# A change to a kernel

A Trainium2 kernel in raw Bass. Each change is traced through the code before it is run; then its result is given, and at the end why.

## The inputs

From the reference program:

~~~python
kernel_name = 'mk_xattn_seq_d1_seqx_r8_e6c2ed'
_drawn_inputs = setup_inputs
def setup_inputs(seed: int=0):
    np.random.seed(seed)
    _w = jnp.asarray
    def _rec_inputs():
        import jax
        import jax.numpy as jnp
        _rk = jax.random.key(seed)
        x = -0.0002928 + 1 * jax.random.normal(jax.random.fold_in(_rk, 1), (16, 100, 128), jnp.float32)
        _lenS = 100 - jax.random.randint(jax.random.fold_in(_rk, 7), (16,), 0, max(1, 100 // 4) + 1, jnp.int32)
        _lenS2 = 1444 - jax.random.randint(jax.random.fold_in(_rk, 8), (16,), 0, max(1, 1444 // 4) + 1, jnp.int32)
        _ctx_1024P = jax.random.normal(jax.random.fold_in(_rk, 11), (16, 16, 128), jnp.float32)
        _ctx_1024c = jax.random.dirichlet(jax.random.fold_in(_rk, 511), 0.3 * jnp.ones((16,), jnp.float32), (16, 1444))
        _ctx_1024t = jnp.einsum('bsk,bkd->bsd', _ctx_1024c, _ctx_1024P)
        _ctx_1024t = _ctx_1024t * jax.lax.rsqrt(jnp.mean(jnp.square(_ctx_1024t)) + 1e-12) * 0.953939
        ctx_1024 = -1.39393e-06 + 0.999914 * (_ctx_1024t + 0.3 * jax.random.normal(jax.random.fold_in(_rk, 611), (16, 1444, 128), jnp.float32))
        return (x, ctx_1024)
    x, ctx_1024 = _rec_inputs()
    def _L0_xattn_setup():
        import jax, jax.numpy as jnp
        import numpy as np
        B, L, D_E = (2, 256, 128)
        H, D_Q = (16, 64)
        EPS = 1e-05
        key = jax.random.key(seed)
        ks = jax.random.split(key, 12)
        s_in = 1.0 / np.sqrt(D_E)
        s_mid = 1.0 / np.sqrt(H * D_Q)
        return {'pre_q': jax.random.normal(ks[0], (B, L, D_E), jnp.float32), 'pre_k': jax.random.normal(ks[1], (B, L, D_E), jnp.float32), 'Wq': jax.random.normal(ks[2], (D_E, H * D_Q), jnp.float32) * s_in, 'bq': jnp.zeros((H * D_Q,), jnp.float32), 'Wk': jax.random.normal(ks[3], (D_E, H * D_Q), jnp.float32) * s_in, 'bk': jnp.zeros((H * D_Q,), jnp.float32), 'Wv': jax.random.normal(ks[4], (D_E, H * D_Q), jnp.float32) * s_in, 'bv': jnp.zeros((H * D_Q,), jnp.float32), 'Wo': jax.random.normal(ks[5], (H * D_Q, D_E), jnp.float32) * s_mid, 'bo': jnp.zeros((D_E,), jnp.float32), 'gamma': jnp.ones((D_E,), jnp.float32), 'beta': jnp.zeros((D_E,), jnp.float32)}
    _L0_xattn_all = _L0_xattn_setup()
    _L0_xattn_in = {k: v for k, v in _L0_xattn_all.items() if k in ('Wq', 'bq', 'Wk', 'bk', 'Wv', 'bv', 'Wo', 'bo', 'gamma', 'beta')}
    del _L0_xattn_all
    return {'x': x, 'ctx_1024': ctx_1024, 'L0_xattn_Wq': _L0_xattn_in['Wq'], 'L0_xattn_bq': _L0_xattn_in['bq'], 'L0_xattn_Wk': _L0_xattn_in['Wk'], 'L0_xattn_bk': _L0_xattn_in['bk'], 'L0_xattn_Wv': _L0_xattn_in['Wv'], 'L0_xattn_bv': _L0_xattn_in['bv'], 'L0_xattn_Wo': _L0_xattn_in['Wo'], 'L0_xattn_bo': _L0_xattn_in['bo'], 'L0_xattn_gamma': _L0_xattn_in['gamma'], 'L0_xattn_beta': _L0_xattn_in['beta']}
def setup_inputs(seed=0):
    import zlib
    import numpy as np
    out = dict(_drawn_inputs(seed))
    spreads = {'L0_xattn_bq': (0.0, 0.417),
     'L0_xattn_bk': (0.0, 0.8),
     'L0_xattn_bv': (0.0, 0.1),
     'L0_xattn_bo': (0.0, 0.1),
     'L0_xattn_gamma': (1.0, 0.2),
     'L0_xattn_beta': (0.0, 0.1)}
    factors = {}
    for name, (base, spread) in spreads.items():
        noise = np.random.default_rng([zlib.crc32(name.encode()), seed]).standard_normal(out[name].shape)
        drawn = base * np.exp(spread * noise) if base else spread * noise
        out[name] = jnp.asarray(drawn.astype(out[name].dtype))
    for name, factor in factors.items():
        out[name] = (out[name] * factor).astype(out[name].dtype)
    return out
~~~

## The kernel

This version passes the check below. Parts that the changes do not touch are left out, as marked.

~~~python
from contextlib import ExitStack
import concourse.bass as bass
from concourse import mybir
ALU = mybir.AluOpType
ACT = mybir.ActivationFunctionType
AX = mybir.AxisListType
F32 = mybir.dt.float32
F16 = mybir.dt.float16
# ... lines 9 to 15 stand in the diff
C_LEAST = 1e-30
NEVER = -1e30
def cross_attention_kernel(nc, x, ctx_in, Wq, bq, Wk, bk, Wv, bv, Wo, bo, gamma, beta, out):
    B, QL, D = x.shape
    KL = ctx_in.shape[1]
    H = Wq.shape[1] // HEAD_DIM
    D_H = H * HEAD_DIM
    PAIRS = H // 2
    ROWS = H * QL
    KT = -(-KL // P)
    KTAIL = KL - (KT - 1) * P
    assert 3 * KTAIL <= P and B % 2 == 0
# ... lines 28 to 38 left out
    TG = 4
    NT = KT // TG
    HG = 4
    NG = H // HG
    XG = 4
    NX = B // XG
    RING = 8
    P32S = 3
    UNSCALES = 4
    SCALE = float(HEAD_DIM) ** -0.5
    G_AT = 1
    G_AT_FIRST = 4
    LOAD_AT = 1
    STORE_AT = 2
# ... lines 53 to 62 stand in the diff
        return first_tile(b) + WHOLE
    def segments(n):
        pair, i = divmod(n, IN_PAIR)
# ... lines 66 to 78 left out
    with ExitStack() as es:
        def sb(name, shape, dt=F32):
            return es.enter_context(nc.sbuf_tensor(name, shape, dt))
        def sem(name):
            return es.enter_context(nc.semaphore(name))
# ... lines 84 to 93 left out
        ident = sb("ident", [P, P])
        early_sb = sb("early_sb", [P, 4, PAIRS, P])
        w_t = [early_sb[:, i] for i in range(3)]
        bv_wide = early_sb[:, 3]
        a16 = early_sb[:, 0:2].rearrange("p i c e -> p (i c e)").bitcast(F16).rearrange(
            "p (h i d) -> p h i d", i=2, d=P)
        x16 = early_sb[:, 2:4].rearrange("p i c e -> p (i c e)").bitcast(F16)[:, 0:2 * B * QL].rearrange(
            "p (b i q) -> p b i q", i=2, q=QL)
        wo_sb = sb("wo_sb", [P, PAIRS, P])
        bv_sb = sb("bv_sb", [P, PAIRS])
        ax_parts = sb("ax_parts", [P, 2, NG])
        ax_max = sb("ax_max", [P, 2])
        ax_top = sb("ax_top", [P, 2])
        ax_un = sb("ax_un", [P, 2])
        ax_scale = sb("ax_scale", [P, 2])
        g_un = sb("g_un", [P, 1])
        rows_sb = sb("rows_sb", [1, 3, P])
# ... lines 111 to 113 left out
        xT = sb("xT", [P, B, QL])
        a_sb = sb("a_sb", [P, H, P])
        m_sb = sb("m_sb", [P, H, P])
        gb_sb = sb("gb_sb", [P, H])
# ... lines 118 to 121 left out
        c_max = sb("c_max", [P, NT + 1])
        c_scaled = sb("c_scaled", [P, KT * D])
        c_top = sb("c_top", [P, 1])
# ... lines 125 to 138 left out
        z = sb("z", [QL, 2, D])
        stats = sb("stats", [QL, 2, 6])
        mv = sb("mv", [QL, 2, 2])
        vpe = sb("vpe", [QL, 2])
        rstd = sb("rstd", [QL, 2])
        mhalf = sb("mhalf", [QL, 1])
        zn = sb("zn", [QL, 2, D])
        zg = sb("zg", [QL, 2, D])
        y = sb("y", [QL, 2, D])
        ps = es.enter_context(nc.psum_tensor("ps", [P, 8, 512], F32))
# ... lines 149 to 158 stand in the diff
        s_zero = sem("key_padding_zeroed")
        s_never = sem("score_padding_set")
        s_bvw = sem("bv_spread")
        s_bqz = sem("bq_pairs_zeroed")
        s_clf = sem("first_context_lo_ready")
        s_gf = sem("first_queries_split")
        s_gb = sem("gb_ready")
        s_fill = sem("prologue_bank_filled")
        s_evd = sem("prologue_bank_emptied_by_vector")
# ... lines 168 to 170 left out
        s_ax = sem("ax_group_max")
        s_axc = sem("ax_partition_max")
        s_axa = sem("ax_max")
        s_axu = sem("ax_unscale_ready")
        s_axs = sem("ax_scale_ready")
        s_16h = sem("ax_hi_ready")
        s_16s = sem("ax_scaled")
# ... lines 178 to 184 stand in the diff
        s_chi = sem("context_hi_ready")
        s_cs = sem("context_scaled")
# ... lines 187 to 192 left out
        s_gv = sem("queries_copied")
        s_part = sem("queries_hi_ready")
        s_gs = sem("queries_split")
# ... lines 196 to 208 left out
        s_z = sem("residual_added")
# ... lines 210 to 212 left out
        s_rd = sem("rstd_ready")
        s_zn = sem("normed_ready")
# ... lines 215 to 236 stand in the diff
        def context_landed(b):
            return 16 * LOADS * (b // 2 + 1)
        def emptied(eng, k):
            if k in BY_VECTOR:
                eng.wait_ge(s_evd, BY_VECTOR.index(k) + 1)
            else:
                eng.wait_ge(s_eva, BY_SCALAR.index(k) + 1)
        def split(bank, n, w):
            return bank[:, 0:n * w].rearrange("p (n w) -> p n w", w=w)
        block = es.enter_context(nc.Block())
        @block.sync
        def _(sp):
            def load_context(b, g):
# ... lines 250 to 252 left out
                sp.dma_start(c_raw[:, par, a:e, :], whole).then_inc(s_c[par], 16)
                if g == NT - 1:
                    tail = ctx_in[b:b + 1, (KT - 1) * P:KL, :].rearrange("o p d -> p o d")
                    for i in range(3):
                        sp.dma_start(c_raw[i * KTAIL:(i + 1) * KTAIL, par, KT - 1:KT, :], tail).then_inc(s_c[par], 16)
            for half in range(2):
                cols = slice(half * D_H // 2, (half + 1) * D_H // 2)
                sp.dma_start(w_raw[0][:, cols], Wq[:, cols]).then_inc(s_w[0][half], 16)
            sp.wait_ge(s_zero, 1)
            for g in range(NT):
                load_context(0, g)
            sp.dma_start(x_sb[:, 0:XG, :], x[0:XG, :, :].rearrange("b q d -> q b d")).then_inc(s_x[0], 16)
            for half in range(2):
                cols = slice(half * D_H // 2, (half + 1) * D_H // 2)
                sp.dma_start(w_raw[2][:, cols], Wv[:, cols]).then_inc(s_w[2][half], 16)
# ... lines 268 to 277 stand in the diff
                if b > 1:
                    sp.wait_ge(s_sc, last_tile(b - 2) + 1)
                sp.dma_start_transpose(ct_hi[:, par, :].rearrange("p (t k) -> p t k", k=P),
                                       c_hi[:, par, :, :].rearrange("p t d -> p (t d)")).then_inc(s_cth[par], 16)
            def transpose_context_lo(b):
                par = b % 2
                if b == 0:
                    sp.wait_ge(s_clf, NT)
                else:
                    sp.wait_ge(s_cl, NT * b)
                if b > 1:
                    sp.wait_ge(s_sc, last_tile(b - 2) + 1)
                sp.dma_start_transpose(ct_lo[:, par, :].rearrange("p (t k) -> p t k", k=P),
                                       c_lo[:, par, :, :].rearrange("p t d -> p (t d)")).then_inc(s_ctl[par], 16)
            def transpose_hi(n):
                par = n % 2
                sp.wait_ge(s_hi, n + 1)
                if n > 1:
                    sp.wait_ge(s_pv, segments_before(n - 1))
                sp.dma_start_transpose(pt_hi[:, par, :, :], p_hi[:, par, 0:(KT - 1) * P]).then_inc(s_th[par], 16)
            def transpose_lo(n):
                par = n % 2
                sp.wait_ge(s_lo, n + 1)
# ... lines 301 to 309 left out
            for n in range(N + 2):
# ... lines 311 to 317 left out
                if LOAD_AT <= r < LOAD_AT + NT and w + 2 < B:
                    if r == LOAD_AT:
                        sp.wait_ge(s_chl, w + 1)
                    load_context(w + 2, r - LOAD_AT)
                if r == CT_HI_AT and w + 1 < B:
                    transpose_context_hi(w + 1)
                if r == CT_LO_AT and w + 1 < B:
# ... lines 325 to 327 left out
            store(B - 2)
            store(B - 1)
            for par in range(2):
                sp.wait_ge(s_out[par], 16 * (B // 2))
# ... lines 332 to 348 stand in the diff
            def project_queries(bank, b, g):
                for c in range(HG):
                    mm = pe.matmul(bank[:, c * QL:(c + 1) * QL], a_sb[:, HG * g + c, :], xT[:, b, :],
                                   start=True, stop=True)
                return mm
            def project_queries_16(bank, b, g):
                for c in range(HG):
                    for a_part, x_part in ((0, 0), (1, 0), (0, 1)):
                        mm = pe.matmul(bank[:, c * QL:(c + 1) * QL], a16[:, HG * g + c, a_part, :], x16[:, b, x_part, :],
                                       start=(a_part + x_part == 0), stop=(x_part == 1))
                return mm
            def project_out(bank, par, heads):
                for h in heads:
                    mm = pe.matmul(bank[0:QL, 0:P], o_t[:, par, h * QL:(h + 1) * QL], m_sb[:, h, :],
                                   start=(h == 0), stop=(h == H - 1), skip_group_check=True)
                return mm
            def transpose_weights(i, half, k):
                bank = take(k)
                pe.wait_ge(s_w[i][half], 16)
                for c in range(4):
                    col = (4 * half + c) * P
                    mm = pe.transpose(bank[:, c * P:(c + 1) * P], w_raw[i][:, col:col + P], ident[:, :])
                mm.then_inc(s_fill, 1)
            def transpose_x(g, k):
                bank = take(k)
                pe.wait_ge(s_x[0 if g == 0 else 1], 16)
                for c in range(XG):
                    mm = pe.transpose(bank[:, c * QL:(c + 1) * QL], x_sb[:, XG * g + c, :], ident[0:QL, 0:QL])
                return mm
            def head_products_by_two(lhs, rhs, g, k):
                even, odd = take(k), take(k + 1)
                for c in range(HG):
                    h = 2 * HG * (g // 2) + 2 * c
                    first = pe.matmul(even[:, c * P:(c + 1) * P], lhs[half_rows(h), h // 2, :],
                                      rhs[half_rows(h), h // 2, :], start=True, stop=True)
                    second = pe.matmul(odd[:, c * P:(c + 1) * P], lhs[half_rows(h + 1), h // 2, :],
                                       rhs[half_rows(h + 1), h // 2, :], start=True, stop=True)
                first.then_inc(s_fill, 1)
                second.then_inc(s_fill, 1)
            def head_products(lhs, rhs, g, k):
                bank = take(k)
                for c, h in enumerate(range(H)[every_other(g)]):
                    mm = pe.matmul(bank[:, c * P:(c + 1) * P], lhs[half_rows(h), h // 2, :],
                                   rhs[half_rows(h), h // 2, :], start=True, stop=True)
                mm.then_inc(s_fill, 1)
            def query_bias(bank):
                pe.wait_ge(s_bq, 32)
                for c in range(PAIRS):
# ... lines 397 to 402 stand in the diff
            for half in range(2):
                for i in range(2):
# ... lines 405 to 424 stand in the diff
                    pe.matmul(bank[:, 0:P], bv_wide[:, c, :], wo_sb[:, c, :], start=(c == 0), stop=False)
                pe.matmul(bank[:, 0:P], ones_row[:, :], rows_sb[:, 0, :], start=False, stop=True)
                pe.matmul(bank[:, P:2 * P], ones_row[:, :], rows_sb[:, 1, :], start=True, stop=True)
# ... lines 428 to 444 stand in the diff
                    if n == first_tile(b):
                        pe.wait_ge(s_cth[b % 2], 16 * (b // 2 + 1))
                    g = (row + rows - 1) // (HG * QL)
                    if b == 0 and g == 0:
                        pe.wait_ge(s_gf, 1)
                    elif row == 0 or g > (row - 1) // (HG * QL):
                        pe.wait_ge(s_gs, NG * b + g)
# ... lines 452 to 455 left out
                for part in range(3):
                    for k in range(3):
                        a, e = KEYW * k, min(KEYW * k + KEYW, KL)
                        for b, row, rows, at in segments(n):
# ... lines 460 to 463 left out
                            mm = pe.matmul(ps[at:at + rows, bank + k, 0:e - a], g, ct, start=(part == 0), stop=(part == 2))
                mm.then_inc(s_sc, 1)
            def weigh(n):
                par = n % 2
                for i, (b, row, rows, at) in enumerate(segments(n)):
# ... lines 469 to 479 left out
                    for t in range(KT):
                        c = c_hi[:, b % 2, t, :] if t < KT - 1 else c_tail[:, b % 2, :]
                        mm = pe.matmul(out_t, c, pt_lo[:, par, t, at:at + rows], start=False, stop=(t == KT - 1))
                    mm.then_inc(s_pv, 1)
# ... lines 484 to 504 stand in the diff
                            pe.wait_ge(s_16, 4)
                        project_queries_16(bank, b, g).then_inc(s_gj, 1)
                g = r - FIN_AT
# ... lines 508 to 514 stand in the diff
                        else:
                            pe.wait_ge(s_z, B - 2)
                        pe.wait_ge(s_ot, SEGS * w)
# ... lines 518 to 536 stand in the diff
                    job(n)
                else:
                    if n == N:
                        pe.wait_ge(s_z, B - 1)
                    pe.wait_ge(s_ot, segments_before(n - LAG))
                    project_out(ps[:, JOB_BANK, :], (B - 1) % 2, range(heads_in(n - LAG - 1) if n > N else 0, heads_in(n - LAG)))
            pe.wait_ge(s_ot, SEGS * B)
            project_out(ps[:, JOB_BANK, :], (B - 1) % 2, range(heads_in(N - 1), H)).then_inc(s_fin, 1)
# ... lines 545 to 564 stand in the diff
            return slice(HG * QL * g, HG * QL * (g + 1))
        def query_group(g):
            return g_raw[:, HG * g:HG * g + HG, :].rearrange("p h q -> p (h q)")
        @block.vector
        def _(dve):
            scaled = lambda o, i, by: dve.tensor_scalar(o, i, by, None, ALU.mult)
            def empty(k):
                empty_prologue(dve, k, s_evd, dve.tensor_copy, scaled)
# ... lines 573 to 575 left out
            dve.memset(ax_parts[:, :, :], 0.0).then_inc(s_axz, 1)
            dve.memset(ones_row[:, :], 1.0).then_inc(s_const, 1)
# ... lines 578 to 590 stand in the diff
                    dve.wait_ge(s_ot, SEGS * (b - UNSCALES + 1))
                un = unscale[:, b % UNSCALES:b % UNSCALES + 1]
                dve.tensor_scalar(un, c_top[:, :], C_LEAST, 1.0 / C_RANGE, ALU.max, ALU.mult).then_inc(s_us, 1)
                dve.wait_ge(s_us, b + 1)
                dve.reciprocal(alpha[:, b % 2:b % 2 + 1], un).then_inc(s_al, 1)
            def copy_queries(b, g, bank):
                heads = slice(HG * g, HG * g + HG)
                by = unscale[:, b % UNSCALES:b % UNSCALES + 1] if b < 3 else g_un_b[:, b % 2:b % 2 + 1]
                return dve.scalar_tensor_tensor(
                    out=g_raw[:, heads, :], in0=split(bank, HG, QL), scalar=by,
# ... lines 601 to 612 stand in the diff
                dve.scalar_tensor_tensor(out=c_lo[:, 0, tiles, :].rearrange("p t d -> p (t d)"),
# ... lines 614 to 621 stand in the diff
                copy_queries(0, g, job_bank(J_G + g)).then_inc(s_evd, 1)
                if g == 1:
                    dve.memset(ps[:, 2, LASTW:KEYW], NEVER).then_inc(s_never, 1)
# ... lines 625 to 637 stand in the diff
                dve.wait_ge(s_axz, 1)
                dve.tensor_reduce(result, data.rearrange("p i d -> p (i d)"), AX.X, ALU.max,
                                  apply_absolute_value=True).then_inc(s_ax, 1)
                if g == 2 * NG - 1:
# ... lines 642 to 654 stand in the diff
                dve.tensor_reduce(nmax[:, n % RING:n % RING + 1], ps[:, bank:bank + 3, 0:KEYW], AX.XY, ALU.max,
                                  negate=True).then_inc(s_nm, 1)
            def row_inverse(n):
                i = n % RING
                dve.wait_ge(s_exp, n + 1)
                dve.tensor_scalar(rsum[:, i:i + 1], psums[:, i:i + 1], 1.0 / P_RANGE, None, ALU.mult).then_inc(s_rs, 1)
                dve.wait_ge(s_rs, n + 1)
                dve.reciprocal(rinv[:, i:i + 1], rsum[:, i:i + 1]).then_inc(s_ri, 1)
            def lo_part(n):
# ... lines 664 to 667 left out
                dve.scalar_tensor_tensor(out=p_lo[:, par, 0:KL], in0=p32[:, n % P32S, 0:KL], scalar=rinv[:, i:i + 1],
                                         in1=p_hi[:, par, 0:KL], op0=ALU.mult, op1=ALU.subtract).then_inc(s_lo, 1)
            def take_queries(b, g):
                dve.wait_ge(s_gj, NG * (b - 1) + g + 1)
                dve.wait_ge(s_gsc, b + 1)
                dve.wait_ge(s_gs, NG * (b - 1) + g)
                copy_queries(b, g, ps[:, JOB_BANK, :]).then_inc(s_gv, 1)
            def take_rows(b):
# ... lines 676 to 680 left out
                dve.tensor_tensor(z[:, par, :], ps[0:QL, JOB_BANK, 0:D], x_sb[:, b, :], ALU.add).then_inc(s_z, 1)
                dve.wait_ge(s_z, b + 1)
# ... lines 683 to 685 left out
            def norm_rows(b):
                par = b % 2
                dve.wait_ge(s_rd, b + 1)
                dve.tensor_scalar(zn[:, par, :], z[:, par, :], mv[:, par, 0:1], rstd[:, par:par + 1], ALU.subtract,
                                  ALU.mult).then_inc(s_zn, 1)
            for n in range(N + 2):
# ... lines 692 to 697 left out
                    row_inverse(n - 1)
                if n >= 2:
# ... lines 700 to 724 stand in the diff
        def _(act):
            for half in range(2):
                cols = slice(half * D_H // 2, (half + 1) * D_H // 2)
                act.dma_start(w_raw[1][:, cols], Wk[:, cols]).then_inc(s_w[1][half], 16)
            act.wait_ge(s_bqz, 1)
            for i in range(2):
                rows = slice(HEAD_DIM * i, HEAD_DIM * i + HEAD_DIM)
                act.dma_start(bq_pairs[rows, :, i:i + 1], bq.rearrange("(c i p o) -> i p c o", i=2, p=HEAD_DIM, o=1)[i],
                              allow_slow_non_contiguous=True).then_inc(s_bq, 16)
            act.wait_ge(s_ident, 1)
            act.activation(table[:, :], ident[:, 0:1], ACT.Exp)
            scaled = lambda o, i, by: act.mul(o, i, by)
            def empty(k):
                empty_prologue(act, k, s_eva, act.copy, scaled)
            def context_hi(b, g):
                if g == 0:
                    act.wait_ge(s_al, b + 1)
                    if b > 1:
                        act.wait_ge(s_pv, SEGS * (b - 1))
# ... lines 744 to 754 stand in the diff
            def exponentials(n):
                i, bank = n % RING, 3 * (n % 2)
# ... lines 757 to 759 left out
                act.activation(p32[:, n % P32S, :].rearrange("p (k w) -> p k w", w=KEYW), ps[:, bank:bank + 3, 0:KEYW],
                               ACT.Exp, bias=nmax[:, i:i + 1], accum_out=psums[:, i:i + 1]).then_inc(s_exp, 1)
            def hi_part(n):
# ... lines 763 to 766 left out
                act.activation(p_hi[:, par, 0:KL], p32[:, n % P32S, 0:KL], ACT.Copy, scale=rinv[:, i:i + 1]).then_inc(s_hi, 1)
# ... lines 768 to 770 left out
                act.activation(p_lo[:, par, KL:KL + 2 * KTAIL].rearrange("p (i k) -> p i k", i=2), tail, ACT.Copy,
                               scale=rinv[:, i:i + 1]).then_inc(s_pt, 1)
            def take_result(n):
                for i, (b, row, rows, at) in enumerate(segments(n)):
# ... lines 775 to 777 left out
                    act.activation(o_t[:, b % 2, row:row + rows], ps[:, O_BANK, at:at + rows], ACT.Copy,
                                   scale=unscale[:, b % UNSCALES:b % UNSCALES + 1]).then_inc(s_ot, 1)
            for n in range(N + LAG):
# ... lines 781 to 786 left out
                if n >= N:
                    continue
# ... lines 789 to 805 stand in the diff
        def _(pool):
            pool.memset(ident[:, :], 0.0).then_inc(s_id0, 1)
            pool.wait_ge(s_id0, 1)
# ... lines 809 to 817 stand in the diff
                if b > 1:
                    pool.wait_ge(s_gv, NG * (b - 2))
                if b > 2:
                    pool.wait_ge(s_axs, 2)
                    pool.tensor_scalar(g_un_b[:, b % 2:b % 2 + 1], g_un[:, :], un, 1.0, ALU.mult, ALU.mult)
                pool.tensor_scalar(gb_b[:, b % 2, :], gb_sb[:, :], un, 1.0, ALU.mult, ALU.mult).then_inc(s_gsc, 1)
            def split_queries(b, g):
                par, cols = b % 2, query_columns(g)
                pool.wait_ge(s_gv, NG * (b - 1) + g + 1)
# ... lines 827 to 829 left out
                pool.wait_ge(s_part, NG * b + g + 1)
                pool.tensor_tensor(g_lo[:, par, cols], query_group(g), g_hi[:, par, cols], ALU.subtract).then_inc(s_gs, 1)
            def context_tail(b):
                par = b % 2
                if b > 1:
                    pool.wait_ge(s_pv, SEGS * (b - 1))
                pool.tensor_copy(c_tail[:, par, :], c_lo[:, par, KT - 1, :]).then_inc(s_tail, 1)
                pool.wait_ge(s_tail, b + 1)
                pool.tensor_copy(c_tail[0:2 * KTAIL, par, :], c_hi[0:2 * KTAIL, par, KT - 1, :]).then_inc(s_chl, 1)
            def context_lo(b):
# ... lines 840 to 850 left out
                pool.wait_ge(s_cl, NT * b)
# ... lines 852 to 858 left out
            def scale_rows(b):
                par = b % 2
                pool.wait_ge(s_zn, b + 1)
                pool.tensor_tensor(zg[:, par, :], zn[:, par, :], rows_b[0:QL, 1, :], ALU.mult).then_inc(s_zg, 1)
# ... lines 863 to 865 left out
                pool.tensor_tensor(y[:, par, :], zg[:, par, :], rows_b[0:QL, 2, :], ALU.add).then_inc(s_y, 1)
            def leave_lo(i, raw, parts, scale):
                n, w = raw.shape[1], raw.shape[2]
                at = c_scaled[:, 0:n * w].rearrange("p (n w) -> p n w", w=w)
                if i:
                    pool.wait_ge(s_16, i)
# ... lines 872 to 890 stand in the diff
                    query_scales(b)
# ... lines 892 to 918 stand in the diff
        'L0_xattn_Wo', 'L0_xattn_bo', 'L0_xattn_gamma', 'L0_xattn_beta']
_OUTS = [((16, 100, 128), 'float32')]
def kernel(**inputs):
# ... lines 922 to 931 left out
    for i, (shape, dtype) in enumerate(_OUTS):
# ... lines 933 to 938 left out
~~~

## The check

Each version is built for the chip and then run in the instruction-level simulator with its race detector on. The run must end, and the outputs must be finite and agree with the reference within bounds. A version can fail by a data race, a semaphore race, a deadlock, NaN or inf, wrong values, a read of memory that it has not written, or a refusal by the build. The simulator fills memory that was never written with NaN and refuses most reads of bytes that still belong to an earlier tile. The race detector takes semaphore waits and drains, with what follows from them, as order. Queue order serves between TensorE's matmuls and transposes, except in the row-tile case below; on another engine it does not order a compute instruction's write after an earlier compute instruction's read, whatever the distance. It also counts as data races, when nothing orders them, two engines on one PSUM bank and 32-partition quadrant, reads included; two matmuls from different row tiles of one tiling mode into one bank and quadrant; and two Pool instructions in which different Q7 cores both read or both write the same 16 partitions, the cores being counted from each operand's start partition. A wait on an engine's compute instruction covers its earlier compute instructions. Most reads of SBUF or PSUM bytes last written under another tensor's name are refused, padding included.

## Change 1, to the kernel above

~~~diff
--- before.py
+++ after.py
@@ -9,7 +9,6 @@
 P = 128
 HEAD_DIM = 64
 EPS = 1e-5
-RMAX = bass.bass_isa.ReduceOp.max
 C_RANGE = 2.0 ** 5
 AX_RANGE = 2.0 ** 14
 P_RANGE = 2.0 ** 14
@@ -53,10 +52,10 @@
     CHI_AT = 5
     FIN_AT = 6
     CMAX_AT = 8
-    CT_HI_AT = 9
-    CT_LO_AT = 10
+    CT_HI_AT = 6
+    CT_LO_AT = 7
     ROWS_AT = 10
-    NORM_AT = 11
+    TOP_AT = 11
     def first_tile(b):
         return IN_PAIR * (b // 2) + MIXED * (b % 2)
     def last_tile(b):
@@ -149,10 +148,14 @@
         O_BANK, JOB_BANK = 6, 7
         s_w = [[sem(f"w_loaded{i}_{half}") for half in range(2)] for i in range(3)]
         s_small = sem("small_loaded")
+        s_wo = sem("wo_loaded")
         s_x = [sem(f"x_loaded{i}") for i in range(2)]
         s_c = [sem(f"context_loaded{i}") for i in range(2)]
         s_bq = sem("bq_loaded")
         s_bvl = sem("bv_loaded")
+        s_top = sem("context_max_spread")
+        s_axt = sem("ax_max_spread")
+        s_ctop = sem("context_max_on_every_partition")
         s_const = sem("constants_set")
         s_id0 = sem("identity_zeroed")
         s_ident = sem("identity_ready")
@@ -178,7 +181,6 @@
         s_16 = sem("ax_split")
         s_am = sem("context_group_max")
         s_cm = sem("context_partition_max")
-        s_ca = sem("context_max")
         s_us = sem("unscale_ready")
         s_al = sem("alpha_ready")
         s_gsc = sem("query_scales_ready")
@@ -215,22 +217,23 @@
         s_zg = sem("gamma_applied")
         s_y = sem("y_ready")
         s_out = [sem(f"stored{i}") for i in range(2)]
-        J_A0, J_X, J_A1 = 4, 6, 7
+        J_A, J_X = 4, 8
         J_G = 9
-        J_V = J_G + NG
-        J_X1 = J_V + 2
-        J_X3 = J_X1 + 2
-        J_R = J_X3 + 1
-        J_M = J_R + 1
-        N_PRO = J_M + NG
-        BY_SCALAR = [1, 3, J_A0 + 1, J_A1 + 1, J_V, J_V + 1, J_X1 + 1, J_M + 1, J_M + 3]
+        J_V0, J_X1, J_V1, J_X2, J_M0, J_X3 = range(J_G + NG, J_G + NG + 6)
+        J_M1, J_M2, J_M3, J_R = range(J_X3 + 1, J_X3 + 5)
+        N_PRO = J_R + 1
+        J_M = (J_M0, J_M1, J_M2, J_M3)
+        BY_SCALAR = [1, 3, J_A + 1, J_A + 2, J_A + 3, J_X, J_V0, J_X1, J_V1, J_M0, J_M1, J_M3]
         BY_VECTOR = [k for k in range(N_PRO) if k not in BY_SCALAR]
-        ONCE = {0: J_V, 1: J_V + 1, 2: J_X1, 3: J_X1 + 1, 8: J_X3, 9: J_R, 10: J_M, 11: J_M + 1, 12: J_M + 2, 17: J_M + 3}
+        ONCE = {0: (J_V0, J_X1), 1: (J_V1, J_X2), 2: (J_M0, J_X3), 8: (J_M1,), 9: (J_M2,), 10: (J_M3,), 17: (J_R,)}
+        FIRST_TOP = 3
+        PARTS_AT = 3
+        AX_AT = 12
+        A16_AT = 13
+        X16_AT = 18
         WARM_UP = 12
         def job_bank(k):
-            return ps[:, k % 8 if k < J_V else O_BANK if k < J_X3 else JOB_BANK, :]
-        def a_group(k):
-            return k - J_A0 if k < J_X else 2 + k - J_A1
+            return ps[:, k % 8 if k < J_V0 else O_BANK if k in (J_V0, J_V1, J_M0) else JOB_BANK, :]
         def every_other(g):
             first = g // 2 * 2 * HG + g % 2
             return slice(first, first + 2 * HG - 1, 2)
@@ -268,10 +271,6 @@
             for g in range(NT):
                 load_context(1, g)
             sp.dma_start(x_sb[:, XG:B, :], x[XG:B, :, :].rearrange("b q d -> q b d")).then_inc(s_x[1], 16)
-            sp.dma_start(wo_sb[:, :, :], Wo.rearrange("(c p) o -> p c o", p=P)).then_inc(s_small, 16)
-            sp.dma_start(bv_sb[:, :], bv.rearrange("(c p) -> p c", p=P), allow_slow_non_contiguous=True).then_inc(s_bvl, 16)
-            for i, r in enumerate((bo, gamma, beta)):
-                sp.dma_start(rows_sb[:, i, :], r.rearrange("(o d) -> o d", o=1)).then_inc(s_small, 16)
             def transpose_context_hi(b):
                 par = b % 2
                 sp.wait_ge(s_chi, NT * (b + 1))
@@ -332,17 +331,9 @@
         @block.tensor
         def _(pe):
             def take(k):
-                if k >= J_X3:
-                    if k == J_X3:
-                        pe.wait_ge(s_gv, NG)
-                    elif k == J_M + 3:
-                        pe.wait_ge(s_gv, 2 * NG)
-                    else:
-                        emptied(pe, k - 1)
-                elif k > J_V:
-                    emptied(pe, k - 1)
-                elif 8 <= k < J_V:
-                    emptied(pe, k - 8)
+                if k >= 8:
+                    emptied(pe, {J_V0: J_A + 2, J_X1: J_A + 3, J_V1: J_V0, J_X2: J_X1, J_M0: J_V1, J_X3: J_X2,
+                                 J_M1: J_X3, J_M2: J_M1, J_M3: J_M2, J_R: J_M3}.get(k, k - 8))
                 return job_bank(k)
             def half_rows(h):
                 return slice(HEAD_DIM * (h % 2), HEAD_DIM * (h % 2) + HEAD_DIM)
@@ -397,6 +388,16 @@
                     mm = pe.matmul(bank[:, XG * QL + 2 * c:XG * QL + 2 * c + 2], w_t[1][:, c, :], bq_pairs[:, c, :],
                                    start=True, stop=True)
                 return mm
+            def spread(column):
+                return column.to_broadcast([P, P])
+            def spread_context_max(bank, b):
+                pe.wait_ge(s_cm, b + 1)
+                pe.matmul(bank[:, 0:P], spread(c_max[:, NT:NT + 1]), ident[:, :], start=True, stop=True).then_inc(s_top, 1)
+            def spread_ax_max(bank):
+                pe.wait_ge(s_axc, 1)
+                for i in range(2):
+                    mm = pe.matmul(bank[:, i * P:(i + 1) * P], spread(ax_max[:, i:i + 1]), ident[:, :], start=True, stop=True)
+                mm.then_inc(s_axt, 1)
             pe.wait_ge(s_ident, 1)
             for _ in range(WARM_UP):
                 pe.transpose(ps[:, JOB_BANK, 0:P], ident[:, :], ident[:, :])
@@ -405,20 +406,22 @@
                     transpose_weights(i, half, 2 * half + i)
             for k in range(4):
                 emptied(pe, k)
-            head_products_by_two(w_t[0], w_t[1], 0, J_A0)
-            transpose_x(0, J_X)
-            query_bias(job_bank(J_X)).then_inc(s_fill, 1)
-            head_products_by_two(w_t[0], w_t[1], 2, J_A1)
-            for k in (J_A0, J_A0 + 1, J_X):
+            head_products_by_two(w_t[0], w_t[1], 0, J_A)
+            query_bias(take(J_X))
+            head_products_by_two(w_t[0], w_t[1], 2, J_A + 2)
+            transpose_x(0, J_X).then_inc(s_fill, 1)
+            spread_context_max(job_bank(J_G + 2), 0)
+            for k in (J_A, J_A + 1, J_X):
                 emptied(pe, k)
             for g in range(NG):
                 if g == 2:
-                    emptied(pe, J_A1)
-                    emptied(pe, J_A1 + 1)
+                    emptied(pe, J_A + 2)
+                    emptied(pe, J_A + 3)
+                    pe.wait_ge(s_ctop, 1)
                 project_queries(take(J_G + g), 0, g).then_inc(s_fill, 1)
             def bias_rows(k):
                 bank = take(k)
-                pe.wait_ge(s_small, 16 * 4)
+                pe.wait_ge(s_small, 16 * 3)
                 pe.wait_ge(s_const, 1)
                 pe.wait_ge(s_bvw, 1)
                 for c in range(PAIRS):
@@ -428,17 +431,19 @@
                 pe.matmul(bank[:, 2 * P:3 * P], ones_row[:, :], rows_sb[:, 2, :], start=True,
                           stop=True).then_inc(s_fill, 1)
             def once(k):
-                if k < J_X1:
-                    transpose_weights(2, k - J_V, k)
+                if k in (J_V0, J_V1):
+                    transpose_weights(2, 0 if k == J_V0 else 1, k)
+                elif k in J_M:
+                    if k == J_M0:
+                        emptied(pe, J_V0)
+                        emptied(pe, J_V1)
+                        pe.wait_ge(s_wo, 16)
+                    head_products(w_t[2], wo_sb, J_M.index(k), k)
                 elif k == J_R:
+                    pe.wait_ge(s_gv, 2 * NG)
                     bias_rows(k)
-                elif k >= J_M:
-                    if k == J_M:
-                        for v in range(J_V, J_X1):
-                            emptied(pe, v)
-                    head_products(w_t[2], wo_sb, k - J_M, k)
                 else:
-                    transpose_x(k - J_X1 + 1, k).then_inc(s_fill, 1)
+                    transpose_x(1 + (J_X1, J_X2, J_X3).index(k), k).then_inc(s_fill, 1)
             def scores(n):
                 bank = 3 * (n % 2)
                 for b, row, rows, at in segments(n):
@@ -484,21 +489,23 @@
             def job(n):
                 w, r = window(n)
                 bank = ps[:, JOB_BANK, :]
-                if n in ONCE:
-                    once(ONCE[n])
+                for k in ONCE.get(n, ()):
+                    once(k)
+                if n == FIRST_TOP:
+                    emptied(pe, J_X3)
+                    spread_context_max(bank, 1)
+                if n == AX_AT:
+                    pe.wait_ge(s_ctop, 3)
+                    spread_ax_max(bank)
                 b, g = w + 1, r - (G_AT if w else G_AT_FIRST)
                 if 0 <= g < NG and b < B:
                     if g > 0:
                         pe.wait_ge(s_gv, NG * (b - 1) + g)
                     elif b == 2:
-                        emptied(pe, J_M + 2)
-                    elif b > 2:
-                        pe.wait_ge(s_z, b - 2)
-                    if b == 1:
-                        emptied(pe, J_G + NG - 1)
+                        pe.wait_ge(s_axu, 1)
+                    else:
+                        pe.wait_ge(s_ctop, b + 1)
                     if b < 3:
-                        if g == 0 and b == 1:
-                            emptied(pe, J_X)
                         project_queries(bank, b, g).then_inc(s_gj, 1)
                     else:
                         if b == 3 and g == 0:
@@ -508,7 +515,8 @@
                 if 0 <= g < NG and w > 0:
                     if g == 0:
                         if w == 1:
-                            for k in range(J_M, J_M + NG):
+                            emptied(pe, J_R)
+                            for k in J_M:
                                 emptied(pe, k)
                         if b < B:
                             pe.wait_ge(s_gv, NG * b)
@@ -518,19 +526,25 @@
                     mm = project_out(bank, (w - 1) % 2, range(HG * g, HG * (g + 1)))
                     if g == NG - 1:
                         mm.then_inc(s_fin, 1)
+                if r == TOP_AT and w + 2 < B:
+                    if w > 0:
+                        pe.wait_ge(s_z, w)
+                    else:
+                        emptied(pe, J_M3)
+                    spread_context_max(bank, w + 2)
             def heads_in(n):
                 return (HALF + P * (n - first_tile(B - 1) - 1)) // QL
             for n in range(N + LAG):
                 if n < N:
                     if n == 0:
-                        for k in (J_G, J_G + 1):
+                        for k in (J_X, J_G, J_G + 1):
                             emptied(pe, k)
                     if n == 1:
-                        for k in (J_A0 + 1, J_G + 2, J_G + 3):
+                        for k in (J_A + 1, J_G + 2, J_G + 3):
                             emptied(pe, k)
                     scores(n)
                 if n == LAG:
-                    emptied(pe, J_X3 - 1)
+                    emptied(pe, J_M0)
                 if n >= LAG:
                     weigh(n - LAG)
                 if n < N:
@@ -545,20 +559,21 @@
         def empty_prologue(eng, k, s_done, copy, scaled):
             eng.wait_ge(s_fill, k + 1)
             bank = job_bank(k)
-            if k < J_A0:
+            if k < J_A:
                 last = copy(w_t[k % 2][:, 4 * (k // 2):4 * (k // 2) + 4, :], split(bank, 4, P))
+            elif k < J_X:
+                last = scaled(a_sb[:, every_other(k - J_A), :], split(bank, HG, P), SCALE)
             elif k == J_X:
                 last = copy(xT[:, 0:XG, :], split(bank, XG, QL))
-            elif k < J_G:
-                last = scaled(a_sb[:, every_other(a_group(k)), :], split(bank, HG, P), SCALE)
-            elif k < J_X1:
-                last = copy(w_t[2][:, 4 * (k - J_V):4 * (k - J_V) + 4, :], split(bank, 4, P))
+            elif k in (J_V0, J_V1):
+                half = 0 if k == J_V0 else 4
+                last = copy(w_t[2][:, half:half + 4, :], split(bank, 4, P))
             elif k == J_R:
                 last = copy(rows_b[:, :, :], split(bank, 3, P))
-            elif k >= J_M:
-                last = scaled(m_sb[:, every_other(k - J_M), :], split(bank, HG, P), 1.0 / P_RANGE)
+            elif k in J_M:
+                last = scaled(m_sb[:, every_other(J_M.index(k)), :], split(bank, HG, P), 1.0 / P_RANGE)
             else:
-                g = k - J_X1 + 1
+                g = 1 + (J_X1, J_X2, J_X3).index(k)
                 last = copy(xT[:, XG * g:XG * g + XG, :], split(bank, XG, QL))
             last.then_inc(s_done, 1)
         def query_columns(g):
@@ -578,13 +593,17 @@
             def context_max(b, g):
                 if g == 0:
                     dve.wait_ge(s_c[b % 2], context_landed(b))
+                    if b > 0:
+                        dve.wait_ge(s_top, b)
                 dve.tensor_reduce(c_max[:, g:g + 1], c_raw[:, b % 2, TG * g:TG * g + TG, :].rearrange("p t d -> p (t d)"),
                                   AX.X, ALU.max, apply_absolute_value=True).then_inc(s_am, 1)
                 if g == NT - 1:
                     dve.wait_ge(s_am, NT * b + NT)
                     dve.tensor_reduce(c_max[:, NT:NT + 1], c_max[:, 0:NT], AX.X, ALU.max).then_inc(s_cm, 1)
-            def context_scale(b):
-                dve.wait_ge(s_ca, b + 1)
+            def context_scale(b, bank):
+                dve.wait_ge(s_top, b + 1)
+                dve.tensor_reduce(c_top[:, :], bank[:, 0:P], AX.X, ALU.max).then_inc(s_ctop, 1)
+                dve.wait_ge(s_ctop, b + 1)
                 if b > 1:
                     dve.wait_ge(s_chl, b - 1)
                 if b >= UNSCALES:
@@ -601,12 +620,10 @@
                     in1=gb_b[:, b % 2, heads].unsqueeze(2).to_broadcast([P, HG, QL]), op0=ALU.mult, op1=ALU.add)
             empty(0)
             empty(2)
+            empty(J_A)
             for g in range(NT):
                 context_max(0, g)
-            empty(J_A0)
-            empty(J_X)
-            dve.tensor_scalar(gb_sb[:, :], job_bank(J_X)[:, XG * QL:XG * QL + H], SCALE, None, ALU.mult).then_inc(s_gb, 1)
-            context_scale(0)
+            context_scale(0, job_bank(J_G + 2))
             for g in range(NT):
                 tiles = slice(TG * g, TG * g + TG)
                 dve.wait_ge(s_chi, g + 1)
@@ -614,8 +631,6 @@
                                          in0=c_raw[:, 0, tiles, :].rearrange("p t d -> p (t d)"), scalar=alpha[:, 0:1],
                                          in1=c_hi[:, 0, tiles, :].rearrange("p t d -> p (t d)"),
                                          op0=ALU.mult, op1=ALU.subtract).then_inc(s_clf, 1)
-                if g == 0:
-                    empty(J_A1)
             dve.wait_ge(s_gsc, 1)
             for g in range(NG):
                 dve.wait_ge(s_fill, J_G + g + 1)
@@ -625,13 +640,14 @@
                     dve.wait_ge(s_part, 1)
                     dve.tensor_tensor(g_lo[:, 0, query_columns(0)], query_group(0), g_hi[:, 0, query_columns(0)],
                                       ALU.subtract).then_inc(s_gf, 1)
-            emptied(dve, J_A0 + 1)
+            emptied(dve, J_A + 1)
             dve.memset(ps[:, 5, LASTW:KEYW], NEVER).then_inc(s_never, 1)
             def parts_max(g):
                 if g < NG:
                     data, result = a_sb[:, HG * g:HG * g + HG, :], ax_parts[:, 0, g:g + 1]
-                    for k in (J_A0, J_A0 + 1, J_A1, J_A1 + 1):
-                        emptied(dve, k)
+                    if g == 0:
+                        for k in range(J_A, J_A + 4):
+                            emptied(dve, k)
                 else:
                     data, result = x_sb[:, XG * (g - NG):XG * (g - NG) + XG, :], ax_parts[0:QL, 1, g - NG:g - NG + 1]
                     dve.wait_ge(s_x[1], 16)
@@ -642,13 +658,13 @@
                     dve.wait_ge(s_ax, 2 * NG)
                     dve.tensor_reduce(ax_max[:, :], ax_parts[:, :, :], AX.X, ALU.max).then_inc(s_axc, 1)
             def parts_scale():
+                dve.wait_ge(s_axt, 1)
+                dve.tensor_reduce(ax_top[:, :], split(ps[:, JOB_BANK, :], 2, P), AX.X, ALU.max).then_inc(s_axa, 1)
                 dve.wait_ge(s_axa, 1)
                 dve.tensor_scalar(ax_un[:, :], ax_top[:, :], C_LEAST, 1.0 / AX_RANGE, ALU.max, ALU.mult).then_inc(s_axu, 1)
                 dve.wait_ge(s_axu, 1)
                 dve.tensor_tensor(g_un[:, :], ax_un[:, 0:1], ax_un[:, 1:2], ALU.mult).then_inc(s_axs, 1)
                 dve.reciprocal(ax_scale[:, :], ax_un[:, :]).then_inc(s_axs, 1)
-            for g in range(NG):
-                parts_max(g)
             def row_max(n):
                 bank = 3 * (n % 2)
                 dve.wait_ge(s_sc, n + 1)
@@ -700,25 +716,26 @@
                     lo_part(n - 2)
                 if n >= N:
                     continue
-                if ONCE.get(n) in BY_VECTOR:
-                    empty(ONCE[n])
+                for k in ONCE.get(n, ()):
+                    if k in BY_VECTOR:
+                        empty(k)
                 if n < NT:
                     context_max(1, n)
-                elif n == NT:
-                    context_scale(1)
+                elif n == FIRST_TOP:
+                    context_scale(1, ps[:, JOB_BANK, :])
                 if CMAX_AT <= r < CMAX_AT + NT and w + 2 < B:
                     context_max(w + 2, r - CMAX_AT)
                 g = r - (G_AT if w else G_AT_FIRST)
                 if 0 <= g < NG and w + 1 < B:
                     take_queries(w + 1, g)
-                if 11 <= n < 11 + NG:
-                    parts_max(NG + n - 11)
-                elif n == 16:
+                if PARTS_AT <= n < PARTS_AT + 2 * NG:
+                    parts_max(n - PARTS_AT)
+                elif n == AX_AT:
                     parts_scale()
-                if r == NORM_AT and w > 0:
+                if r == TOP_AT and w > 0:
                     norm_rows(w - 1)
-                if r == NORM_AT and w + 2 < B:
-                    context_scale(w + 2)
+                if r == TOP_AT and w + 2 < B:
+                    context_scale(w + 2, ps[:, JOB_BANK, :])
             take_rows(B - 1)
             norm_rows(B - 1)
         @block.scalar
@@ -744,11 +761,11 @@
                 tiles = slice(TG * g, TG * g + TG)
                 act.activation(c_hi[:, b % 2, tiles, :], c_raw[:, b % 2, tiles, :], ACT.Copy,
                                scale=alpha[:, b % 2:b % 2 + 1]).then_inc(s_chi, 1)
-            for k in (1, 3, J_A0 + 1):
+            for k in (1, 3, J_A + 1, J_A + 2, J_A + 3, J_X):
                 empty(k)
+            act.activation(gb_sb[:, :], job_bank(J_X)[:, XG * QL:XG * QL + H], ACT.Copy, scale=SCALE).then_inc(s_gb, 1)
             for g in range(NT):
                 context_hi(0, g)
-            empty(J_A1 + 1)
             for g in range(NG):
                 emptied(act, J_G + g)
                 act.copy(g_hi[:, 0, query_columns(g)], query_group(g)).then_inc(s_part, 1)
@@ -789,17 +806,19 @@
                 w, r = window(n)
                 if CHI_AT <= r < CHI_AT + NT and w + 1 < B:
                     context_hi(w + 1, r - CHI_AT)
-                if ONCE.get(n) in BY_SCALAR:
-                    empty(ONCE[n])
-                if 17 <= n < 17 + NG:
-                    g = n - 17
+                for k in ONCE.get(n, ()):
+                    if k in BY_SCALAR:
+                        empty(k)
+                if A16_AT <= n < A16_AT + NG:
+                    g = n - A16_AT
                     act.wait_ge(s_axs, 2)
                     act.activation(a16[:, HG * g:HG * g + HG, 0, :], a_sb[:, HG * g:HG * g + HG, :], ACT.Copy,
                                    scale=ax_scale[:, 0:1]).then_inc(s_16h, 1)
-                elif 17 + NG <= n < 17 + NG + NX:
-                    g = n - 17 - NG
-                    for k in range(J_X1, N_PRO):
-                        emptied(act, k)
+                elif X16_AT <= n < X16_AT + NX:
+                    g = n - X16_AT
+                    if g == 0:
+                        for k in range(J_V0, N_PRO):
+                            emptied(act, k)
                     act.activation(x16[:, XG * g:XG * g + XG, 0, :], xT[:, XG * g:XG * g + XG, :], ACT.Copy,
                                    scale=ax_scale[:, 1:2]).then_inc(s_16h, 1)
         @block.gpsimd
@@ -809,9 +828,11 @@
             pool.affine_select(out=ident[:, :], in_=ident[:, :], compare_op=ALU.not_equal, fill=1.0, base=0,
                                pattern=[[-1, P]], channel_multiplier=1).then_inc(s_ident, 1)
             pool.memset(c_raw[:, :, KT - 1, :], 0.0).then_inc(s_zero, 1)
-            def context_top(b):
-                pool.wait_ge(s_cm, b + 1)
-                pool.partition_all_reduce(c_top[:, :], c_max[:, NT:NT + 1], P, RMAX).then_inc(s_ca, 1)
+            pool.wait_ge(s_x[0], 16)
+            pool.dma_start(wo_sb[:, :, :], Wo.rearrange("(c p) o -> p c o", p=P)).then_inc(s_wo, 16)
+            pool.dma_start(bv_sb[:, :], bv.rearrange("(c p) -> p c", p=P), allow_slow_non_contiguous=True).then_inc(s_bvl, 16)
+            for i, r in enumerate((bo, gamma, beta)):
+                pool.dma_start(rows_sb[:, i, :], r.rearrange("(o d) -> o d", o=1)).then_inc(s_small, 16)
             def query_scales(b):
                 un = unscale[:, b % UNSCALES:b % UNSCALES + 1]
                 pool.wait_ge(s_al, b + 1)
@@ -872,19 +893,17 @@
                 pool.tensor_scalar(at, raw, scale, 1.0, ALU.mult, ALU.mult).then_inc(s_16s, 1)
                 pool.wait_ge(s_16s, i + 1)
                 pool.tensor_tensor(parts[:, :, 1, :], at, parts[:, :, 0, :], ALU.subtract).then_inc(s_16, 1)
-            context_top(0)
             pool.wait_ge(s_gb, 1)
             query_scales(0)
-            pool.wait_ge(s_clf, NT)
-            context_tail(0)
             for g in range(1, NG):
                 cols = query_columns(g)
                 pool.wait_ge(s_part, g + 1)
                 pool.tensor_tensor(g_lo[:, 0, cols], query_group(g), g_hi[:, 0, cols], ALU.subtract).then_inc(s_gs, 1)
+            pool.wait_ge(s_clf, NT)
+            context_tail(0)
             pool.wait_ge(s_bvl, 16)
             pool.tensor_copy(bv_wide[:, :, :],
                              bv_sb[:, :].unsqueeze(2).to_broadcast([P, PAIRS, P])).then_inc(s_bvw, 1)
-            context_top(1)
             for w in range(B):
                 b = w + 1
                 if b < B:
@@ -892,27 +911,26 @@
                     for g in range(NG):
                         split_queries(b, g)
                     if w == 1:
-                        pool.wait_ge(s_axc, 1)
-                        pool.partition_all_reduce(ax_top[:, :], ax_max[:, :], P, RMAX).then_inc(s_axa, 1)
+                        pool.wait_ge(s_16h, NG)
+                        for i in range(2):
+                            heads = slice(i * H // 2, (i + 1) * H // 2)
+                            leave_lo(i, a_sb[:, heads, :], a16[:, heads], ax_scale[:, 0:1])
+                        pool.wait_ge(s_16, 2)
                     context_lo(b)
                     if w == 1:
                         emptied(pool, J_R)
                         emptied(pool, J_X3)
+                        pool.wait_ge(s_ax, 2 * NG)
                         pool.tensor_tensor(x_sb[:, :, :], x_sb[:, :, :], rows_b[0:QL, 0:1, :].to_broadcast([QL, B, D]),
                                            ALU.add).then_inc(s_xres, 1)
+                        pool.wait_ge(s_16h, NG + NX)
+                        for i in range(2):
+                            batches = slice(i * B // 2, (i + 1) * B // 2)
+                            leave_lo(2 + i, xT[:, batches, :], x16[:, batches], ax_scale[:, 1:2])
+                        pool.wait_ge(s_16, 4)
                 if w > 0:
                     inverse_deviation(w - 1)
-                if w + 2 < B:
-                    context_top(w + 2)
-                if w > 0:
                     scale_rows(w - 1)
-                if w == 1:
-                    pool.wait_ge(s_16h, NG + NX)
-                    for i in range(2):
-                        heads, batches = slice(i * H // 2, (i + 1) * H // 2), slice(i * B // 2, (i + 1) * B // 2)
-                        leave_lo(2 * i, a_sb[:, heads, :], a16[:, heads], ax_scale[:, 0:1])
-                        leave_lo(2 * i + 1, xT[:, batches, :], x16[:, batches], ax_scale[:, 1:2])
-                    pool.wait_ge(s_16, 4)
             inverse_deviation(B - 1)
             scale_rows(B - 1)
 _INS = ['x', 'ctx_1024', 'L0_xattn_Wq', 'L0_xattn_bq', 'L0_xattn_Wk', 'L0_xattn_bk', 'L0_xattn_Wv', 'L0_xattn_bv',
~~~

### Trace

1. Hunks in order.
- Constants: `RMAX` goes; `CT_HI_AT`/`CT_LO_AT` become 6/7; `NORM_AT` becomes `TOP_AT`.
- Semaphores: adds `s_wo`, `s_top`, `s_axt`, `s_ctop`; drops `s_ca`.
- Job numbers, `ONCE`, `BY_SCALAR`, `job_bank` and PE `take` are rewritten.
- Wo, bv, bo, gamma and beta loads move from sync to pool.
- PE gains `spread_context_max` and `spread_ax_max`; its prologue, `once` and `job` change.
- Vector gets a new prologue order, a PSUM read in `context_scale` and `parts_scale`, and moved `parts_max`.
- Scalar empties more jobs and writes `gb_sb`; the a16/x16 times move.
- Pool loses `partition_all_reduce`; `leave_lo` and the context tail move.

2. Numbers. H=16, HG=4, NG=4. J_A=4..7 (banks 4..7), J_X=8 (bank 0), J_G=9..12 (banks 1..4). J_V0=13, J_X1=14, J_V1=15, J_X2=16, J_M0=17, J_X3=18, J_M1=19, J_M2=20, J_M3=21, J_R=22. Bank 6 holds 13, 15, 17; bank 7 holds 14, 16, 18..22.

3. Do the fill and empty counts match? PE increments `s_fill` for 0..3, then 4,5, then 6,7, then `transpose_x(0, J_X)` gives 9, then 9..12, 13,14, 15,16, 17,18, 19, 20, 21, 22: ascending. Scalar empties 1,3,5,6,7,8,13,14,15,17,19,21; vector 0,2,4,9..12,16,18,20,22. Both follow their lists.

4. Is the spread right? With `column.to_broadcast([P, P])` as the stationary operand and the identity moving, out[m,n] = column[n] on every m; `tensor_reduce` over the free axis gives the maximum everywhere. `c_max` is written on 128 partitions; `ax_parts` is zeroed first, so the 28 spare rows are finite. One matmul output is 128 fp32, within a bank. The Trainium skill does not say whether a zero step is refused for the stationary operand; nothing printed refuses it.

5. `s_cm`/`s_top` reuse: `context_max(b, 0)` waits `s_top >= b`, hence after PE read column NT. `c_top` is guarded by `dve.wait_ge(s_ctop, b + 1)` for the read and by the earlier `s_us` wait for the rewrite.

6. Prologue banks. Spread for b=0 goes into bank 3, emptied by `for k in range(4)`; job 11 rewrites it after `pe.wait_ge(s_ctop, 1)`. Scalar reads bank 0 for `gb_sb` after its `s_eva` increment; can scores(0) write bank 0 under it? `emptied(J_G)` comes from a vector copy that waited `s_gsc >= 1`, and pool waited `s_gb` before that. Ordered.

7. Loads. `pe.wait_ge(s_wo, 16)` precedes the first use of `wo_sb`; `s_small` gets three increments and is awaited at 48; pool waits `s_bvl` before reading `bv_sb`. Closed.

8. Walk of bank 7 on PE, n from 0. n=0: job 14, after `emptied(7)`. n=1: 16, after 14. n=2: 18, after 16. n=3: `emptied(pe, J_X3)` then spread b=1. n=4: g=0, b=1 waits `s_ctop >= 2`. n=5, 6, 7: g=1, 2, 3 wait `s_gv >= 1, 2, 3`. At n=7 `project_queries(bank, 1, 3)` raises `s_gj` to 4, and vector answers in `take_queries(1, 3)`: it waits `s_gj >= 4`, reads bank 7, raises `s_gv` to 4.

9. n=8: `ONCE[8] = (J_M1,)`, so `head_products(w_t[2], wo_sb, 1, 19)` calls `take(19)`. The map gives J_X3, so PE waits `s_evd >= 9`. `BY_VECTOR.index(18)` is 8, and vector makes that increment at n=2. The `k not in ONCE`-style query guard is absent: neither `once` nor `head_products` waits `s_gv >= 4`. The removed `take` had `pe.wait_ge(s_gv, NG)` for the job that stood at n=8. So does anything else order the read of g=3 before this write?

10. Candidates at n=8 before `job(8)`. `scores(8)` reuses banks 0..2; the wait is left out, but the reuse needs tile 6, whose row maximum vector issues in iteration 6, before the take in iteration 7. Its `s_gs` wait is for b=0, at most 3. `weigh(8 - LAG)`: LAG is not printed, yet the passing version filled its O_BANK job J_X1+1 in `job(3)` and awaited it at `n == LAG` ahead of the job, so LAG is at least 4. Tile 4 or earlier needs `lo_part(4)`, in vector iteration 6. The sync queue does wait on pool's `context_lo(1)`, which follows `split_queries(1, 3)` and `s_gv >= 4`, but only at r=7; tile 4's transposes depend on parts ready by iteration 6. No printed chain reaches `s_gv = 4`.

11. Correction of wording in step 9: the guard absent is simply a `s_gv >= 4` wait. The consequence is PE writing columns 0..511 of bank 7 on all quadrants while vector may still read columns 0..399 of them. The PSUM page says TensorE writes and VectorE reads on one bank and quadrant need a semaphore, and a collision gives wrong data. PE queue order covers only its own writes.

12. Rest of bank 7. n=9: 20 after 19; n=10: 21 after 20; n=11: `emptied(J_M3)` then spread b=2; n=12: `s_ctop >= 3` then ax; n=13: `s_axu >= 1`, set after the vector read; n=14..16 on `s_gv`; n=17: J_R waits `s_gv >= 8`; n=18: `emptied(J_R)`; r=11 of w=1: `s_z >= 1`. Every other handover has its wait, which makes n=8 the exception.

13. Bank 6: 13 after job 6, 15 after 13, 17 after 15, weigh after `emptied(J_M0)`. J_M0 reads `w_t[2]` after both V jobs. Closed.

14. a16/x16 overlay. a16 covers `w_t[0:2]`, written from n=13 after `s_axs`, which follows `emptied` of 4..7. x16 covers `w_t[2]` and `bv_wide`, written at n=18 after all of 13..22. Pool waits `s_16h >= 4`, then 8, and `s_ax >= 8` before changing `x_sb`. PE's b=3 waits `s_16 >= 4`; no cycle appears, since scalar needs only J_R from n=17.

15. Weighing. Arithmetic, counts and progress close; legality of the broadcast stationary operand is a small residue. The unordered pair at n=7/8 on bank 7 needs no unlucky timing for a detector that follows semaphores. The left-out waits in `scores` are the only place that could hide an order. The forecast is a data race between vector's `copy_queries(1, 3)` and PE's J_M1 matmuls.

Verdict before the run: it fails with a data race (chance of passing: 12 in 100).

### Result

The version failed with a data race.

~~~text
PsumBankConflict: PSUM bank conflict (core 0): PE WRITE(ps) and the earlier DVE READ(ps) both use PSUM bank 7, partitions 0-31, and nothing orders them: the earlier instruction is DVE instruction #70 and engine PE is only synchronized with DVE instructions through #64.
Prior Instruction I-12959 : DVE TensorScalarPtr wait:S[queries_split]>=3 out=[dt.float32@g_raw_set+1200:[[1600, 128], [1, 400]]] in=[dt.float32@ps_set+3584:[[4096, 128], [1, 400]], dt.float32@unscale_set+1:[[4, 128], [1, 1]], dt.float32@gb_b_set+28:[[32, 128], [1, 4], [0, 100]]] op0=AluOpType.mult reverse0=False op1=AluOpType.add reverse1=False apply_transpose=False is_tensor_scalar_addr=False is_scalar_tensor_tensor=True is_tensor_tensor_scan=False negate_second_output=False  update:S[queries_copied]++1
Current Instruction I-2141 :  PE Matmult wait:S[prologue_bank_emptied_by_vector]>=9 out=[dt.float32@ps_set+3584:[[4096, 128], [1, 128]]] in=[dt.float32@wo_sb_set+65536:[[1024, 64], [1, 128]], dt.float32@early_sb_set+264192:[[4096, 64], [1, 128]]] start_tensor_calc=True stop_tensor_calc=True tile_size=(64, 128) tile_position=(64, 0) 
~~~

## Trying a fix

Step 9 found it. The DVE read at `g_raw_set+1200` with `unscale_set+1` is `copy_queries(1, 3)`, DVE #70; PE, synchronized through #64, writes bank 7 for `J_M1` with only `prologue_bank_emptied_by_vector` >= 9 awaited. `J_M1` must await `s_gv >= NG`; `J_R` already awaits `2 * NG`.

~~~diff
--- before.py
+++ after.py
@@ -439,4 +439,6 @@
                         emptied(pe, J_V1)
                         pe.wait_ge(s_wo, 16)
+                    if k == J_M1:
+                        pe.wait_ge(s_gv, NG)
                     head_products(w_t[2], wo_sb, J_M.index(k), k)
                 elif k == J_R:
~~~

The fourth increment of `s_gv` comes from the very read in the message, so PE writes bank 7 only after it. The vector engine makes it in iteration 7 from `s_gj` at 4, which PE raised in `job(7)`, so no cycle appears. The later handovers of bank 7 each have a wait. The remaining risk is a second fault behind this one, such as the Pool reuse of `c_scaled` by the moved `leave_lo` calls, whose order rests partly on left-out lines. Chance of passing: 76 in 100.

The patched version passed the check.

The run confirms the forecast: with the `s_gv >= NG` wait the version passes, though it was not run on a chip. The patch cures the fault and gives up no part of the change. Only the overlap of the `J_M1` matmuls with the last copy goes, and that was the race. The doubt about `c_scaled` brought no failure.

## Why change 1 failed

Two engines on one PSUM bank and quadrant need an order between them, by the check and by the PSUM page of the Trainium skill. In the passing kernel the job at n=8 was `J_X3`, and `take` held `pe.wait_ge(s_gv, NG)` for it; the renumbering lost that wait. The page measures errors and wrong reads on trn2 when such accesses overlap, so both could occur on a chip; the failing version was not run there.

The trace in hindsight. The forecast before the first run was right, and step 9 decided it: job 19 waits for job 18 alone, emptied at n=2, and nothing guards the g=3 read of n=7.

Step 15 is false in "The left-out waits in `scores` are the only place that could hide an order": `weigh` also has left-out lines before its matmuls, and it runs before `job(8)` too.

Step 10 rested in part on left-out lines, among them the waits of `scores` and `weigh`, the value of LAG and the sync loop. The result settles that doubt, since PE was synchronized with DVE only through #64 and the read is #70.

The patched version retains the broadcast stationary operand, so the build and the simulator accept it; its behaviour on a chip was not run.

To carry over. When one-off jobs that share a PSUM bank with a recurring job are renumbered or moved, list the bank's users in issue order and check that each write is ordered, by its own wait or through other waits, after every reader of the immediately preceding contents, not merely after the previous one-off job.
